# Cross-attention, self-attention and a top-2 mixture-of-experts layer

A Trainium2 kernel in raw Bass, and a series of changes to it. Each change is traced through the code, then its result is given.

The kernel handles 512 tokens as four tiles of 128, with every engine running its own instruction stream and semaphores ordering them. For attention, PE folds weight matrices from `squares`, writes score chunks to PSUM, ACT exponentiates them into `prob` with one sum per chunk in `lsum`, and DVE does maxima, normalisation and residual adds. For the ten experts, weights are split into high and low FP32R parts, and a software pipeline runs `hidden` on PE, Gelu on ACT, the low remainder `hlo` on DVE and `down` on PE. Eight `down` steps accumulate one expert into a pair of `OUT_BANK` banks, the pairs alternating between experts. `gather` on DVE multiplies a pair by the gate weights into `tmp` and adds `tmp` to `acc`, counted by `out_read` and `acc_add`.

## The inputs

The reference program's inputs, by name, type and shape:

~~~text
x: float32 [8, 64, 256]
ctx_1024: float32 [8, 1601, 256]
L0_xattn_Wq: float32 [256, 256]
L0_xattn_bq: float32 [256]
L0_xattn_Wk: float32 [256, 256]
L0_xattn_bk: float32 [256]
L0_xattn_Wv: float32 [256, 256]
L0_xattn_bv: float32 [256]
L0_xattn_Wo: float32 [256, 256]
L0_xattn_bo: float32 [256]
L0_attn_Wq: float32 [256, 256]
L0_attn_bq: float32 [256]
L0_attn_Wk: float32 [256, 256]
L0_attn_bk: float32 [256]
L0_attn_Wv: float32 [256, 256]
L0_attn_bv: float32 [256]
L0_ffn_centroids: float32 [8, 256]
L0_ffn_routing_bias: float32 [8]
L0_ffn_Wfc_r: float32 [8, 1024, 256]
L0_ffn_Wproj_r: float32 [8, 256, 1024]
L0_ffn_Wfc_sh: float32 [2, 1024, 256]
L0_ffn_Wproj_sh: float32 [2, 256, 1024]
~~~

## The kernel

This version passes the check below. Parts that the changes do not touch are left out, as marked.

~~~python
from contextlib import ExitStack
import concourse.bass as bass
from concourse import mybir
ALU = mybir.AluOpType
ACT = mybir.ActivationFunctionType
AX_X = mybir.AxisListType.X
F32 = mybir.dt.float32
F32R = mybir.dt.float32r
U32 = mybir.dt.uint32
P = 128
D = 256
C = D // P
B, SQ, KV = 8, 64, 1601
T = B // 2
N = B * SQ
F = 1024
J = F // P
SHARED, ROUTED, TOP = 2, 8, 2
E = SHARED + ROUTED
KT = -(-KV // P)
KREM = KV - (KT - 1) * P
BANK = 512
SCH = -(-KV // BANK)
TG = -(-KT // 4)
STEP_W = C * P + D
EPS = 1e-5
SCALE = 1.0 / 16.0
MASKED = -3.0e38
XWQT, XWKT, XWVT, XWO, AWQ, AWK, AWVT = range(7)
XBQ, XBK, XBV, ABQ, ABK, CENT = range(6)
NCOLS = CENT + ROUTED
def scols(ch):
    return slice(ch * BANK, min(KV, (ch + 1) * BANK))
def build(nc, x_d, ctx_d, ctxT_d, squares_d, cols_d, rows_d, experts_d, out_d):
    with ExitStack() as whole:
        def sb(name, shape, dt=F32, stack=whole):
            return stack.enter_context(nc.sbuf_tensor(name, shape, dt))
        def sem(name):
            return whole.enter_context(nc.semaphore(name))
# ... lines 40 to 43 left out
        sel = sb("sel", [E, E, P], F32R)
        cols = sb("cols", [P, C, NCOLS])
        rows = sb("rows", [P, 2 * D + ROUTED])
        vecs = sb("vecs", [P, 10])
        xs = sb("xs", [P, T, D])
        xn = sb("xn", [P, T, D])
        xT = sb("xT", [P, C, N])
        cq = sb("cq", [P, T])
        stats = sb("stats", [P, T, 6])
        mv = sb("mv", [P, T, 2])
        veps = sb("veps", [P, T])
        rstd = sb("rstd", [P, T])
        cmax = sb("cmax", [P, SCH])
        small = sb("small", [P, 8])
        nb = sb("nb", [P, 1])
        lsum = sb("lsum", [P, 2, SCH])
        linv = sb("linv", [P, 2])
        c2 = sb("c2", [P, 1])
        small2 = sb("small2", [P, 8])
        nb2 = sb("nb2", [P, 1])
        lsum2 = sb("lsum2", [P, 1])
        xh = sb("xh", [P, C, N], F32R)
        xl = sb("xl", [P, C, N], F32R)
        rz = sb("rz", [P, 2, T, ROUTED])
        sg = sb("sg", [P, 2, T, ROUTED])
        top8 = sb("top8", [P, T, 8])
        idx8 = sb("idx8", [P, T, 8], U32)
        idxf = sb("idxf", [P, T, TOP])
        hot = sb("hot", [P, TOP, T, ROUTED])
        gat = sb("gat", [P, TOP, T, ROUTED])
        g2 = sb("g2", [P, TOP, T])
# ... lines 75 to 79 left out
        with ExitStack() as phase1:
            ctx, ctxT = [None, None], [None, None]
            for i in range(2):
                ctx[i] = sb(f"ctx{i}", [P, 2, KT, D], F32, phase1)
                ctxT[i] = sb(f"ctxT{i}", [P, 2, C, KV], F32, phase1)
            squares = sb("squares", [P, 7, C, D], F32, phase1)
            aq = sb("aq", [P, C, D], F32, phase1)
            wvo = sb("wvo", [P, C, D], F32, phase1)
            a2 = sb("a2", [P, C, D], F32, phase1)
            bcast = sb("bcast", [P, 3, C, P], F32, phase1)
            qT = sb("qT", [P, C, N], F32, phase1)
            prob = sb("prob", [P, KV], F32, phase1)
            probT = sb("probT", [P, KT, P], F32, phase1)
            mix = sb("mix", [P, D], F32, phase1)
# ... lines 94 to 106 left out
        whi[1] = sb("whi1", [P, J, STEP_W], F32R)
        wlo[1] = sb("wlo1", [P, J, STEP_W], F32R)
        bc = sb("bc", [P, E, N])
        hraw = sb("hraw", [P, 2, N])
        hhi = sb("hhi", [P, 2, N], F32R)
        hlo = sb("hlo", [P, 2, N], F32R)
        acc = sb("acc", [P, C, N])
        tmp = sb("tmp", [P, C, N])
        psum = whole.enter_context(nc.psum_tensor("psum", [P, 8 * BANK], F32))
        def bank(b, lo=0, n=BANK):
            return psum[:, b * BANK + lo:b * BANK + lo + n]
        SC = 0
        PT = 4
        PO = 6
        MISC = 7
        x_in, query_squares_in, squares_in, cols_in, rows_in = (
            sem("x_in"), sem("query_squares_in"), sem("squares_in"), sem("cols_in"), sem("rows_in"))
        ctx_in = [sem("ctx0_in"), sem("ctx1_in")]
        ctxT_in = [sem("ctxT0_in"), sem("ctxT1_in")]
        raw_in = [sem("raw0_in"), sem("raw1_in")]
        consts = sem("consts")
        pool_own, dve_own, act_own = sem("pool_own"), sem("dve_own"), sem("act_own")
        bcast_ready = sem("bcast_ready")
        fold_ps, fold_act, fold_dve = sem("fold_ps"), sem("fold_act"), sem("fold_dve")
        var_ready, rstd_ready = sem("var_ready"), sem("rstd_ready")
        xn1_ready, xT_ps, xT_sb, q_ps, q_sb, cq_ps, cq_sb = (
            sem("xn1_ready"), sem("xT_ps"), sem("xT_sb"), sem("q_ps"), sem("q_sb"), sem("cq_ps"), sem("cq_sb"))
        scores_ps, nb_ready, exp_done = sem("scores_ps"), sem("nb_ready"), sem("exp_done")
        probT_ps, probT_act, probT_dve = sem("probT_ps"), sem("probT_act"), sem("probT_dve")
        pv_ps, mix_ready, mixT_ps, mixT_sb = sem("pv_ps"), sem("mix_ready"), sem("mixT_ps"), sem("mixT_sb")
        proj_ps, x1_ready, xn2_ready, xn2T_ps, xn2T_sb = (
            sem("proj_ps"), sem("x1_ready"), sem("xn2_ready"), sem("xn2T_ps"), sem("xn2T_sb"))
        tq_ps, tq_sb, c2_sb = sem("tq_ps"), sem("tq_sb"), sem("c2_sb")
        sc2_ps, sm_ready, nb2_ready, prob2_ready = (
            sem("sc2_ps"), sem("sm_ready"), sem("nb2_ready"), sem("prob2_ready"))
        v_ps, v_sb, prob2T_ps, prob2T_sb = sem("v_ps"), sem("v_sb"), sem("prob2T_ps"), sem("prob2T_sb")
        z_ps, x2_ready, xn3_ready, xn3T_ps, xn3T_sb = (
            sem("z_ps"), sem("x2_ready"), sem("xn3_ready"), sem("xn3T_ps"), sem("xn3T_sb"))
        xh_ready, xl_ready = sem("xh_ready"), sem("xl_ready")
        route_ps, rz_ready, sig_ready, gap_ready, gate_exp = (
            sem("route_ps"), sem("rz_ready"), sem("sig_ready"), sem("gap_ready"), sem("gate_exp"))
        comb_ready, combT_ps, combTh_ready, combTl_ready = (
            sem("comb_ready"), sem("combT_ps"), sem("combTh_ready"), sem("combTl_ready"))
        bc_ps, bc_sb = sem("bc_ps"), sem("bc_sb")
        whi_ready, wlo_ready = sem("whi_ready"), sem("wlo_ready")
        hidden_ps, gelu_done, hhi_ready, hlo_ready = (
            sem("hidden_ps"), sem("gelu_done"), sem("hhi_ready"), sem("hlo_ready"))
        down_ps, out_read = sem("down_ps"), sem("out_read")
        acc_add, accT_ps, y_ready, y_out = sem("acc_add"), sem("accT_ps"), sem("y_ready"), sem("y_out")
        PAIR = 2 * J
        TURNS = E // 2
        LEAD = 2
        WLEAD = J + LEAD
        H_BANK, OUT_BANK, BC_BANK = 0, 2, 6
        block = whole.enter_context(nc.Block())
        @block.sync
        def _(sp):
            sp.dma_start(xs[:, :, :], x_d.rearrange("(t p) d -> p t d", p=P)).then_inc(x_in, 16)
            sp.dma_start(squares[:, 0:2], squares_d[:, 0:2]).then_inc(query_squares_in, 16)
            sp.dma_start(cols[:, :, :], cols_d.rearrange("(c p) n -> p c n", p=P)).then_inc(cols_in, 16)
            for t in range(T):
                if t >= 2:
                    sp.wait_ge(scores_ps, SCH * (t - 1))
                sp.dma_start(ctxT[t % 2][:, :, :, :],
                             ctxT_d[2 * t:2 * t + 2].rearrange("b (c p) k -> p b c k", p=P)
                             ).then_inc(ctxT_in[t % 2], 16)
                if t == 0:
                    sp.dma_start(squares[:, 2:7], squares_d[:, 2:7]).then_inc(squares_in, 16)
                    sp.dma_start(rows[:, :], rows_d.partition_broadcast(P)).then_inc(rows_in, 16)
                if t >= 2:
                    sp.wait_ge(pv_ps, t - 1)
                for b in range(2):
                    sp.dma_start(ctx[t % 2][:, b, 0:KT - 1, :],
                                 ctx_d[2 * t + b, 0:(KT - 1) * P].rearrange("(k p) d -> p k d", p=P)
                                 ).then_inc(ctx_in[t % 2], 16)
                    sp.dma_start(ctx[t % 2][0:KREM, b, KT - 1, :],
                                 ctx_d[2 * t + b, (KT - 1) * P:KV]).then_inc(ctx_in[t % 2], 16)
            sp.dma_start(raw[0][:, :, :], experts_d[0]).then_inc(raw_in[0], 16)
            sp.wait_ge(pv_ps, T - 1)
            sp.wait_ge(scores_ps, SCH * (T - 1))
            sp.dma_start(raw[1][:, :, :], experts_d[1]).then_inc(raw_in[1], 16)
            with sp.Fori(1, TURNS) as i:
                sp.wait_ge(wlo_ready, i * PAIR - J)
                sp.dma_start(raw[0][:, :, :], experts_d[bass.ds(2 * i, 1)].rearrange("e p j w -> p (e j) w")
                             ).then_inc(raw_in[0], 16)
                sp.wait_ge(wlo_ready, i * PAIR)
                sp.dma_start(raw[1][:, :, :], experts_d[bass.ds(2 * i + 1, 1)].rearrange("e p j w -> p (e j) w")
                             ).then_inc(raw_in[1], 16)
            sp.wait_ge(y_ready, 2)
            sp.dma_start(out_d.rearrange("(t p) d -> p t d", p=P), xs[:, :, :]).then_inc(y_out, 16)
            sp.wait_ge(y_out, 16)
        @block.gpsimd
        def _(pool):
            own = [0]
            def link(ins):
                own[0] += 1
                ins.then_inc(pool_own, 1)
                pool.wait_ge(pool_own, own[0])
            pool.memset(neghalf[:, :], -0.5).then_inc(consts, 1)
            link(pool.memset(ident[:, :], 0.0))
            pool.affine_select(out=ident[:, :], in_=ident[:, :], compare_op=ALU.not_equal, fill=1.0, base=0,
                               pattern=[[-1, P]], channel_multiplier=1).then_inc(consts, 1)
            pool.memset(ones[:, :], 1.0).then_inc(consts, 1)
            link(pool.memset(mask[:, :], 0.0))
            link(pool.affine_select(out=mask[:, :], in_=mask[:, :], compare_op=ALU.is_ge, fill=MASKED, base=0,
                                    pattern=[[-1, P]], channel_multiplier=1))
            pool.memset(mask[SQ:P, 0:SQ], MASKED).then_inc(consts, 1)
            link(pool.memset(sel_f[:, :, :], 0.0))
            link(pool.affine_select(out=sel_f[:, :, :], in_=sel_f[:, :, :], compare_op=ALU.not_equal, fill=1.0,
                                    base=0, pattern=[[-1, E], [0, P]], channel_multiplier=1))
            pool.tensor_copy(sel[:, :, :], sel_f[:, :, :]).then_inc(consts, 1)
            pool.iota(iota8[:, :, :], pattern=[[0, T], [1, ROUTED]], base=0, channel_multiplier=0,
                      allow_small_or_imprecise_dtypes=True).then_inc(consts, 1)
            pool.memset(comb[:, :, 0:SHARED], 1.0).then_inc(consts, 1)
            pool.wait_ge(consts, 7)
            pool.wait_ge(var_ready, 1)
            pool.tensor_tensor(rstd[:, :], veps[:, :], neghalf[:, :], ALU.pow).then_inc(rstd_ready, 1)
            for t in range(T):
                for norm in range(2):
                    pool.wait_ge(var_ready, 2 + 2 * t + norm)
                    pool.tensor_tensor(rstd[:, t:t + 1], veps[:, t:t + 1], neghalf[:, t:t + 1], ALU.pow
                                       ).then_inc(rstd_ready, 1)
        @block.tensor
        def _(pe):
            def mm(out, lhsT, rhs, first, last):
                return pe.matmul(out, lhsT, rhs, start=first, stop=last)
            def fold(b, left, right):
                for m in range(C):
                    for k in range(C):
                        ins = mm(bank(b, m * D, D), squares[:, left, k, m * P:(m + 1) * P],
                                 squares[:, right, k, :], k == 0, k == C - 1)
                ins.then_inc(fold_ps, 1)
            def fold_vec(at, left, col):
                for m in range(C):
                    for k in range(C):
                        ins = mm(bank(3, D + at + m, 1), squares[:, left, k, m * P:(m + 1) * P],
                                 cols[:, k, col:col + 1], k == 0, k == C - 1)
                return ins
            def fold_dot(at, spread, col):
                for k in range(C):
                    ins = mm(bank(3, D + at, 1), bcast[:, spread, k, :], cols[:, k, col:col + 1],
                             k == 0, k == C - 1)
                return ins
            pe.wait_ge(query_squares_in, 16)
            fold(0, XWQT, XWKT)
            pe.wait_ge(cols_in, 16)
            fold_vec(0, XWKT, XBQ)
            fold_vec(2, XWQT, XBK)
            pe.wait_ge(bcast_ready, 3)
            fold_dot(4, 0, XBK).then_inc(fold_ps, 1)
            pe.wait_ge(consts, 7)
            pe.wait_ge(xn1_ready, T)
            for t in range(T):
                for c in range(C):
                    ins = pe.transpose(bank(PT + t // 2, (t % 2) * D + c * P, P),
                                       xn[:, t, c * P:(c + 1) * P], ident[:, :])
                if t % 2 == 1:
                    ins.then_inc(xT_ps, 1)
            pe.wait_ge(fold_act, 1)
# ... lines 266 to 279 left out
            ins.then_inc(cq_ps, 1)
            def scores(t, ch):
                if t == 0 and ch == 0:
                    pe.wait_ge(q_sb, 2)
                    pe.wait_ge(cq_sb, 1)
                if ch == 0:
                    pe.wait_ge(ctxT_in[t % 2], 16 * (t // 2 + 1))
                if t >= 1:
                    pe.wait_ge(exp_done, SCH * (t - 1) + ch + 1)
                s = scols(ch)
                for c in range(C):
                    for b in range(2):
                        ins = mm(psum[b * SQ:(b + 1) * SQ, s], qT[:, c, t * P + b * SQ:t * P + (b + 1) * SQ],
                                 ctxT[t % 2][:, b, c, s], c == 0, c == C - 1)
                ins.then_inc(scores_ps, 1)
            def transpose_probs(t, g):
                if g == 0:
                    pe.wait_ge(exp_done, SCH * (t + 1))
                n = TG * t + g
                if g % 2 == 0 and t >= 1 or g >= 2:
# ... lines 300 to 324 left out
            def chain_mixT(t):
                pe.wait_ge(mix_ready, t + 1)
                if t >= 1:
                    pe.wait_ge(xn3T_sb, t)
                for c in range(C):
                    ins = pe.transpose(bank(MISC, c * P, P), mix[:, c * P:(c + 1) * P], ident[:, :])
                ins.then_inc(mixT_ps, 1)
            def chain_proj(t):
                pe.wait_ge(mixT_sb, t + 1)
                if t == 0:
                    pe.wait_ge(fold_act, 2)
                for c in range(C):
                    ins = mm(bank(MISC, 0, D), mixT[:, c, :], wvo[:, c, :], c == 0, c == C - 1)
                ins.then_inc(proj_ps, 1)
            def chain_xn2T(t):
                pe.wait_ge(xn2_ready, t + 1)
                for c in range(C):
                    ins = pe.transpose(bank(MISC, c * P, P), xn[:, t, c * P:(c + 1) * P], ident[:, :])
                ins.then_inc(xn2T_ps, 1)
            def chain_tq(t):
                pe.wait_ge(xn2T_sb, t + 1)
                if t == 0:
                    pe.wait_ge(fold_act, 3)
                    pe.wait_ge(fold_dve, 3)
                for m in range(C):
                    for k in range(C):
                        mm(bank(MISC, m * P, P), a2[:, k, m * P:(m + 1) * P], xn2T[:, k, :],
                           k == 0, k == C - 1)
                for k in range(C):
                    ins = mm(bank(MISC, D, 1), xn2T[:, k, :], vecs[:, 7 + k:8 + k], k == 0, k == C - 1)
                ins.then_inc(tq_ps, 1)
            def chain_scores(t):
                pe.wait_ge(tq_sb, C * (t + 1))
                pe.wait_ge(c2_sb, t + 1)
                for c in range(C):
                    ins = mm(bank(MISC, 0, P), tq[:, c, :], xn2T[:, c, :], c == 0, c == C - 1)
                ins.then_inc(sc2_ps, 1)
            def chain_v(t):
                pe.wait_ge(sm_ready, t + 1)
                for c in range(C):
                    ins = mm(bank(MISC, 0, D), xn2T[:, c, :], squares[:, AWVT, c, :], c == 0, c == C - 1)
                ins.then_inc(v_ps, 1)
            def chain_prob2T(t):
                pe.wait_ge(prob2_ready, t + 1)
                pe.wait_ge(v_sb, t + 1)
                pe.transpose(bank(MISC, 0, P), prob2[:, :], ident[:, :]).then_inc(prob2T_ps, 1)
            def chain_z(t):
                pe.wait_ge(prob2T_sb, t + 1)
                mm(bank(MISC, 0, D), prob2T[:, :], v2[:, :], True, True).then_inc(z_ps, 1)
            def chain_xn3T(t):
                pe.wait_ge(xn3_ready, t + 1)
                for c in range(C):
                    ins = pe.transpose(bank(MISC, c * P, P), xn[:, t, c * P:(c + 1) * P], ident[:, :])
                ins.then_inc(xn3T_ps, 1)
            scores(0, 0)
            pe.wait_ge(squares_in, 16)
            pe.wait_ge(bcast_ready, 3)
            scores(0, 1)
            scores(0, 2)
            for m in range(C):
                for k in range(C):
                    ins = mm(bank(PT, m * D, D), squares[:, XWVT, k, m * P:(m + 1) * P],
                             squares[:, XWO, k, :], k == 0, k == C - 1)
            ins.then_inc(fold_ps, 1)
            for m in range(C):
                for k in range(C):
                    ins = mm(bank(PT + 1, m * D, D), squares[:, AWQ, k, m * P:(m + 1) * P],
                             squares[:, AWK, k, :], k == 0, k == C - 1)
            ins.then_inc(fold_ps, 1)
            for k in range(C):
                mm(bank(PO, 0, D), bcast[:, 1, k, :], squares[:, XWO, k, :], k == 0, k == C - 1)
            for m in range(C):
                for k in range(C):
                    mm(bank(PO, D + m, 1), squares[:, AWK, k, m * P:(m + 1) * P],
                       cols[:, k, ABQ:ABQ + 1], k == 0, k == C - 1)
                for k in range(C):
                    mm(bank(PO, D + 2 + m, 1), squares[:, AWQ, k, m * P:(m + 1) * P],
                       cols[:, k, ABK:ABK + 1], k == 0, k == C - 1)
            for k in range(C):
# ... lines 404 to 453 left out
            def hidden(g, s):
                w, j = (s // J) % 2, s % J
                h = bank(H_BANK + s % 2)
                parts = ((whi, xh), (whi, xl), (wlo, xh))
                for c in range(C):
                    for n, (wp, xp) in enumerate(parts):
                        ins = mm(h, wp[w][:, j, c * P:(c + 1) * P], xp[:, c, :],
                                 c == 0 and n == 0, c == C - 1 and n == len(parts) - 1)
                ins.then_inc(hidden_ps, 1)
            def down(s):
                w, j = (s // J) % 2, s % J
                parts = ((whi, hhi), (wlo, hhi), (whi, hlo))
                for n, (wp, hp) in enumerate(parts):
                    for m in range(C):
                        ins = mm(bank(OUT_BANK + 2 * w + m), wp[w][:, j, C * P + m * P:C * P + (m + 1) * P],
                                 hp[:, s % 2, :], j == 0 and n == 0, j == J - 1 and n == len(parts) - 1)
                ins.then_inc(down_ps, 1)
            pe.wait_ge(xl_ready, T)
            for g in range(LEAD):
                pe.wait_ge(wlo_ready, g + 1)
                hidden(g, g)
            pe.wait_ge(comb_ready, 1)
            for t in range(T):
                ins = pe.transpose(bank(BC_BANK + 1, t * P, P)[0:E, :], comb[:, t, :], ident[:, :])
            ins.then_inc(combT_ps, 1)
            pe.wait_ge(combTl_ready, 1)
            for e in range(E):
                if e >= 2:
                    pe.wait_ge(bc_sb, e - 1)
                mm(bank(BC_BANK + e % 2), sel[:, e, :], combTh[:, :], True, False)
                mm(bank(BC_BANK + e % 2), sel[:, e, :], combTl[:, :], False, True).then_inc(bc_ps, 1)
            def turn(i, last):
                for s in range(PAIR):
                    g = i * PAIR + s
                    pe.wait_ge(hlo_ready, g + 1)
                    if s % J == 0 and not (isinstance(i, int) and i == 0):
                        pe.wait_ge(out_read, 2 * i + s // J)
                    down(s)
                    if not last or s + LEAD < PAIR:
                        pe.wait_ge(gelu_done, g + 1)
                        pe.wait_ge(wlo_ready, g + LEAD + 1)
                        hidden(g + LEAD, s + LEAD)
            with pe.Fori(0, TURNS - 1) as i:
                turn(i, False)
            turn(TURNS - 1, True)
            pe.wait_ge(acc_add, E + 1)
            for t in range(T):
                for c in range(C):
                    ins = pe.transpose(bank(H_BANK + t // 2, (t % 2) * D + c * P, P),
                                       acc[:, c, t * P:(t + 1) * P], ident[:, :])
                if t % 2 == 1:
                    ins.then_inc(accT_ps, 1)
        @block.scalar
        def _(act):
# ... lines 508 to 516 left out
            for h in range(2):
                act.wait_ge(q_ps, h + 1)
                for c in range(C):
                    ins = act.activation(qT[:, c, 2 * h * P:2 * (h + 1) * P].rearrange("p (t n) -> p t n", t=2),
                                         bank(PO + h).rearrange("p (t c n) -> p t c n", t=2, c=C)[:, :, c, :],
                                         ACT.Identity, bias=vecs[:, c:c + 1])
                ins.then_inc(q_sb, 1)
            act.wait_ge(fold_ps, 3)
            act.activation(wvo[:, :, :].rearrange("p c d -> p (c d)"), bank(PT), ACT.Copy).then_inc(fold_act, 1)
            act.wait_ge(fold_ps, 4)
            act.activation(a2[:, :, :].rearrange("p c d -> p (c d)"), bank(PT + 1), ACT.Copy, scale=SCALE
                           ).then_inc(fold_act, 1)
            def exps(t, ch):
                act.wait_ge(nb_ready, t + 1)
                s = scols(ch)
                act.activation(prob[:, s], psum[:, s], ACT.Exp, bias=nb[:, :], accum_out=lsum[:, t % 2, ch:ch + 1]
                               ).then_inc(exp_done, 1)
            def probT_copy(t, g):
                act.wait_ge(probT_ps, TG * t + g + 1)
                act.activation(probT[:, 4 * g:4 * g + 4, :].rearrange("p k n -> p (k n)"), bank(PT + g % 2),
                               ACT.Copy).then_inc(probT_act, 1)
            def xn2T_copy(t):
                act.wait_ge(xn2T_ps, t + 1)
                act.activation(xn2T[:, :, :].rearrange("p c n -> p (c n)"), bank(MISC, 0, D), ACT.Copy
                               ).then_inc(xn2T_sb, 1)
            def tq_copy(t):
                act.wait_ge(tq_ps, t + 1)
                for c in range(C):
                    act.activation(tq[:, c, :], bank(MISC, c * P, P), ACT.Identity, bias=vecs[:, 5 + c:6 + c]
                                   ).then_inc(tq_sb, 1)
            def exp2(t):
                act.wait_ge(nb2_ready, t + 1)
                act.activation(prob2[:, :], sm[:, :], ACT.Exp, bias=nb2[:, :], accum_out=lsum2[:, :]
                               ).then_inc(prob2_ready, 1)
            def prob2T_copy(t):
                act.wait_ge(prob2T_ps, t + 1)
                act.activation(prob2T[:, :], bank(MISC, 0, P), ACT.Copy).then_inc(prob2T_sb, 1)
            def xn3T_copy(t):
                tok = slice(t * P, (t + 1) * P)
                act.wait_ge(xn3T_ps, t + 1)
                act.activation(xT[:, :, tok], bank(MISC, 0, D).rearrange("p (c n) -> p c n", c=C), ACT.Copy
                               ).then_inc(xn3T_sb, 1)
                act.wait_ge(xn3T_sb, t + 1)
                act.activation(xh[:, :, tok], xT[:, :, tok], ACT.Copy).then_inc(xh_ready, 1)
            def split_high(g, s):
                w, j = (s // J) % 2, s % J
                act.activation(whi[w][:, j, :], raw[w][:, j, :], ACT.Copy).then_inc(whi_ready, 1)
# ... lines 564 to 591 left out
            act.activation(g2[:, :, :].rearrange("p k t -> p (k t)"), g2[:, :, :].rearrange("p k t -> p (k t)"),
                           ACT.Exp).then_inc(gate_exp, 1)
            def stage(g, s):
                act.wait_ge(hidden_ps, g + 1)
                if not (isinstance(g, int) and g < 2):
                    act.wait_ge(hlo_ready, g - 1)
                act.activation(hraw[:, s % 2, :], bank(H_BANK + s % 2), ACT.Gelu).then_inc(gelu_done, 1)
                act.wait_ge(gelu_done, g + 1)
                if not (isinstance(g, int) and g < 2):
                    act.wait_ge(down_ps, g - 1)
                act.activation(hhi[:, s % 2, :], hraw[:, s % 2, :], ACT.Copy).then_inc(hhi_ready, 1)
# ... lines 603 to 611 left out
            def turn(i, last):
                for s in range(PAIR):
                    g = i * PAIR + s
                    if not last or s + LEAD < PAIR:
                        stage(g + LEAD, s + LEAD)
                    if not last or s + WLEAD < PAIR:
                        if (s + WLEAD) % J == 0:
                            w = ((s + WLEAD) // J) % 2
                            act.wait_ge(raw_in[w], 16 * (i + 2 - (0 if (s + WLEAD) >= PAIR else 1)))
                        split_high(g + WLEAD, s + WLEAD)
# ... lines 622 to 625 left out
        def _(dve):
            own = [0]
            def link(ins):
                own[0] += 1
                ins.then_inc(dve_own, 1)
                dve.wait_ge(dve_own, own[0])
            def norm(t, ready):
                link(dve.bn_stats(stats[:, t, :], xs[:, t, :]))
                link(dve.bn_aggr(mv[:, t, :], stats[:, t, :]))
                dve.tensor_scalar(veps[:, t:t + 1], mv[:, t, 1:2], EPS, None, ALU.add).then_inc(var_ready, 1)
                dve.wait_ge(rstd_ready, ready)
                return dve.tensor_scalar(xn[:, t, :], xs[:, t, :], mv[:, t, 0:1], rstd[:, t:t + 1],
                                         ALU.subtract, ALU.mult)
            dve.wait_ge(x_in, 16)
            for t in range(T):
                ins = dve.bn_stats(stats[:, t, :], xs[:, t, :])
# ... lines 642 to 644 left out
            link(ins)
            dve.tensor_scalar(veps[:, :], mv[:, :, 1], EPS, None, ALU.add).then_inc(var_ready, 1)
            dve.wait_ge(consts, 7)
            dve.wait_ge(cols_in, 16)
            for n, col in enumerate((XBQ, XBV, ABQ)):
                for c in range(C):
# ... lines 651 to 659 left out
            dve.wait_ge(cq_ps, 1)
            dve.tensor_scalar(cq[:, :], bank(0, 0, T), vecs[:, 4:5], None, ALU.add).then_inc(cq_sb, 1)
            def max_chunk(t, ch):
                dve.wait_ge(scores_ps, SCH * t + ch + 1)
                ins = dve.tensor_reduce(cmax[:, ch:ch + 1], psum[:, scols(ch)], AX_X, ALU.max)
                if ch == SCH - 1:
                    link(ins)
                    link(dve.tensor_reduce(small[:, 0:1], cmax[:, :], AX_X, ALU.max))
                    link(dve.tensor_tensor(small[:, 1:2], small[:, 0:1], cq[:, t:t + 1], ALU.add))
                    if t >= 1:
                        dve.wait_ge(exp_done, SCH * t)
                    dve.tensor_tensor(nb[:, :], cq[:, t:t + 1], small[:, 1:2], ALU.subtract).then_inc(nb_ready, 1)
            for ch in range(SCH - 1):
                max_chunk(0, ch)
            dve.wait_ge(fold_ps, 5)
            dve.wait_ge(rows_in, 16)
            dve.tensor_tensor(mix[:, :], bank(PO, 0, D), rows[:, 0:D], ALU.add).then_inc(fold_dve, 1)
            dve.tensor_scalar(vecs[:, 5:10], bank(PO, D, 5), SCALE, None, ALU.mult).then_inc(fold_dve, 1)
            dve.wait_ge(fold_dve, 2)
            for t in range(T):
                ins = dve.tensor_tensor(xs[:, t, :], xs[:, t, :], mix[:, :], ALU.add)
            link(ins)
            max_chunk(0, SCH - 1)
            def probT_copy(t, g):
                dve.wait_ge(probT_ps, TG * t + g + 1)
                if g == TG - 1:
                    ins = dve.tensor_copy(probT[0:KREM, KT - 1, :], bank(PT + g % 2, 0, P)[0:KREM, :])
                else:
                    ins = dve.tensor_copy(probT[:, 4 * g:4 * g + 4, :].rearrange("p k n -> p (k n)"),
                                          bank(PT + g % 2))
                ins.then_inc(probT_dve, 1)
            def mix_scale(t):
                dve.wait_ge(exp_done, SCH * (t + 1))
                link(dve.tensor_reduce(small[:, 2:3], lsum[:, t % 2, :], AX_X, ALU.add))
                link(dve.reciprocal(linv[:, 0:1], small[:, 2:3]))
                dve.wait_ge(pv_ps, t + 1)
                dve.tensor_scalar(mix[:, :], bank(PO, 0, D), linv[:, 0:1], None, ALU.mult).then_inc(mix_ready, 1)
            def mixT_copy(t):
                dve.wait_ge(mixT_ps, t + 1)
                dve.tensor_copy(mixT[:, :, :].rearrange("p c n -> p (c n)"), bank(MISC, 0, D)
                                ).then_inc(mixT_sb, 1)
            def x1_add(t):
                dve.wait_ge(proj_ps, t + 1)
                dve.tensor_tensor(xs[:, t, :], bank(MISC, 0, D), xs[:, t, :], ALU.add).then_inc(x1_ready, 1)
            def norm2(t):
                dve.wait_ge(x1_ready, t + 1)
                norm(t, 2 + 2 * t).then_inc(xn2_ready, 1)
            def c2_copy(t):
                dve.wait_ge(tq_ps, t + 1)
                dve.wait_ge(tq_sb, C * (t + 1))
                dve.tensor_scalar(c2[:, :], bank(MISC, D, 1), vecs[:, 9:10], None, ALU.add).then_inc(c2_sb, 1)
            def softmax2(t):
                dve.wait_ge(sc2_ps, t + 1)
                dve.wait_ge(c2_sb, t + 1)
                dve.tensor_tensor(sm[:, :], bank(MISC, 0, P), mask[:, :], ALU.add).then_inc(sm_ready, 1)
                dve.wait_ge(sm_ready, t + 1)
                link(dve.tensor_reduce(small2[:, 0:1], sm[:, :], AX_X, ALU.max))
                link(dve.tensor_tensor(small2[:, 1:2], small2[:, 0:1], c2[:, :], ALU.add))
                dve.tensor_tensor(nb2[:, :], c2[:, :], small2[:, 1:2], ALU.subtract).then_inc(nb2_ready, 1)
            def v_copy(t):
                dve.wait_ge(v_ps, t + 1)
                dve.tensor_tensor(v2[:, :], bank(MISC, 0, D), rows[:, D:2 * D], ALU.add).then_inc(v_sb, 1)
            def x2_add(t):
                dve.wait_ge(prob2_ready, t + 1)
                link(dve.reciprocal(linv[:, 1:2], lsum2[:, :]))
                dve.wait_ge(z_ps, t + 1)
                dve.scalar_tensor_tensor(xs[:, t, :], bank(MISC, 0, D), linv[:, 1:2], xs[:, t, :],
                                         ALU.mult, ALU.add).then_inc(x2_ready, 1)
                dve.wait_ge(x2_ready, t + 1)
                norm(t, 3 + 2 * t).then_inc(xn3_ready, 1)
                dve.wait_ge(xn3_ready, t + 1)
                link(dve.tensor_tensor(xs[:, t, :], xs[:, t, :], xn[:, t, :], ALU.add))
            def split_x(t):
                tok = slice(t * P, (t + 1) * P)
                dve.wait_ge(xh_ready, t + 1)
                dve.tensor_tensor(xl[:, :, tok], xT[:, :, tok], xh[:, :, tok].bitcast(F32), ALU.subtract
                                  ).then_inc(xl_ready, 1)
            def split_low(g, s):
                w, j = (s // J) % 2, s % J
                dve.wait_ge(whi_ready, g + 1)
                dve.tensor_tensor(wlo[w][:, j, :], raw[w][:, j, :], whi[w][:, j, :].bitcast(F32), ALU.subtract
                                  ).then_inc(wlo_ready, 1)
# ... lines 742 to 773 left out
            dve.tensor_tensor(rz[:, 1, :, :], zflat,
                              rows[:, 2 * D:2 * D + ROUTED].unsqueeze(1).to_broadcast([P, T, ROUTED]),
                              ALU.add).then_inc(rz_ready, 1)
            dve.wait_ge(sig_ready, 1)
            sgf = sg[:, :, :, :].rearrange("p a t e -> p (a t e)")
# ... lines 779 to 793 left out
            link(ins)
            link(dve.tensor_reduce(g2[:, :, :], gat[:, :, :, :], AX_X, ALU.add))
            link(dve.tensor_tensor(gm[:, 0, :], g2[:, 0, :], g2[:, 1, :], ALU.max))
            for k in range(TOP):
                ins = dve.tensor_tensor(g2[:, k, :], g2[:, k, :], gm[:, 0, :], ALU.subtract)
            ins.then_inc(gap_ready, 1)
            dve.wait_ge(gate_exp, 1)
            link(dve.tensor_tensor(gm[:, 0, :], g2[:, 0, :], g2[:, 1, :], ALU.add))
            link(dve.reciprocal(gm[:, 1, :], gm[:, 0, :]))
            for k in range(TOP):
                ins = dve.tensor_tensor(g2[:, k, :], g2[:, k, :], gm[:, 1, :], ALU.mult)
            link(ins)
            for k in range(TOP):
                ins = dve.tensor_tensor(gat[:, k, :, :], hot[:, k, :, :],
                                        g2[:, k, :].unsqueeze(2).to_broadcast([P, T, ROUTED]), ALU.mult)
            link(ins)
            dve.tensor_tensor(comb[:, :, SHARED:E], gat[:, 0, :, :], gat[:, 1, :, :], ALU.add
                              ).then_inc(comb_ready, 1)
            def stage(g, s):
                dve.wait_ge(hhi_ready, g + 1)
                dve.tensor_tensor(hlo[:, s % 2, :], hraw[:, s % 2, :], hhi[:, s % 2, :].bitcast(F32),
                                  ALU.subtract).then_inc(hlo_ready, 1)
            def gather(e, w, first=False):
                dve.wait_ge(down_ps, J * e + J)
                for m in range(C):
                    if isinstance(e, int):
                        weight = bc[:, e, :]
                    else:
                        weight = bc[:, bass.ds(e, 1), :].rearrange("p e n -> p (e n)")
                    ins = dve.tensor_tensor(tmp[:, m, :], bank(OUT_BANK + 2 * w + m), weight, ALU.mult)
                ins.then_inc(out_read, 1)
                dve.wait_ge(out_read, e + 1)
                dve.tensor_tensor(acc[:, :, :], acc[:, :, :], tmp[:, :, :], ALU.add).then_inc(acc_add, 1)
            dve.memset(acc[:, :, :], 0.0).then_inc(acc_add, 1)
            dve.wait_ge(combTh_ready, 1)
            dve.tensor_tensor(combTl[:, :], bank(BC_BANK + 1)[0:E, :], combTh[:, :].bitcast(F32), ALU.subtract
                              ).then_inc(combTl_ready, 1)
            for g in range(LEAD):
                stage(g, g)
                split_low(J + g, J + g)
            dve.wait_ge(bc_sb, E)
            dve.wait_ge(acc_add, 1)
            def turn(i, last):
                for s in range(PAIR):
                    g = i * PAIR + s
                    if not last or s + LEAD < PAIR:
                        stage(g + LEAD, s + LEAD)
                    if not last or s + WLEAD < PAIR:
                        split_low(g + WLEAD, s + WLEAD)
                    if s % J == J - 1:
                        dve.wait_ge(acc_add, 2 * i + s // J + 1)
                        gather(2 * i + s // J, s // J)
            with dve.Fori(0, TURNS - 1) as i:
                turn(i, False)
            turn(TURNS - 1, True)
            for h in range(2):
                dve.wait_ge(accT_ps, h + 1)
                dve.tensor_tensor(xs[:, 2 * h:2 * h + 2, :].rearrange("p t d -> p (t d)"), bank(H_BANK + h),
                                  xs[:, 2 * h:2 * h + 2, :].rearrange("p t d -> p (t d)"), ALU.add
                                  ).then_inc(y_ready, 1)
def kernel(**inputs):
    import numpy as np
    import concourse.bacc as bacc
    from concourse import mybir as mb
    from concourse.bass_utils import run_bass_kernel_spmd
    a = {k: np.asarray(v) for k, v in inputs.items()}
    def up(w):
        return w.reshape(-1, J, P, C, P).transpose(0, 4, 1, 3, 2).reshape(-1, P, J, C * P)
    def down(w):
        return w.reshape(-1, D, J, P).transpose(0, 3, 2, 1)
    squares = np.stack([a["L0_xattn_Wq"].T, a["L0_xattn_Wk"].T, a["L0_xattn_Wv"].T, a["L0_xattn_Wo"],
                        a["L0_attn_Wq"], a["L0_attn_Wk"], a["L0_attn_Wv"].T])
    arrays = {
        "x_in_dram": a["x"].reshape(N, D),
        "ctx_dram": a["ctx_1024"],
        "ctxT_dram": a["ctx_1024"].transpose(0, 2, 1),
        "squares_dram": squares.reshape(7, C, P, D).transpose(2, 0, 1, 3),
        "cols_dram": np.concatenate([np.stack([a["L0_xattn_bq"], a["L0_xattn_bk"], a["L0_xattn_bv"],
                                               a["L0_attn_bq"], a["L0_attn_bk"]]),
# ... lines 873 to 880 left out
    args = [nc.dram_tensor(k, v.shape, mb.dt.from_np(v.dtype), kind="ExternalInput").ap() for k, v in arrays.items()]
    out = nc.dram_tensor("out_dram", (N, D), mb.dt.float32, kind="ExternalOutput").ap()
# ... lines 883 to 886 left out
~~~

## The check

Each version is built for the chip and then run in the instruction-level simulator with its race detector on. The run must end, and the outputs must be finite and agree with the reference within bounds. A version can fail by a data race (a PSUM bank conflict among them), a semaphore race, a deadlock, NaN or inf, wrong values, a read of memory that it has not written, or a refusal by the build. The simulator fills memory that was never written with NaN and refuses most reads of bytes that still belong to an earlier tile.

## Change 1, to the kernel above

~~~diff
--- before.py
+++ after.py
@@ -56,7 +56,7 @@
         cmax = sb("cmax", [P, SCH])
         small = sb("small", [P, 8])
         nb = sb("nb", [P, 1])
-        lsum = sb("lsum", [P, 2, SCH])
+        lsum = sb("lsum", [P, SCH])
         linv = sb("linv", [P, 2])
         c2 = sb("c2", [P, 1])
         small2 = sb("small2", [P, 8])
@@ -119,8 +119,7 @@
         PT = 4
         PO = 6
         MISC = 7
-        x_in, query_squares_in, squares_in, cols_in, rows_in = (
-            sem("x_in"), sem("query_squares_in"), sem("squares_in"), sem("cols_in"), sem("rows_in"))
+        x_in, squares_in, cols_in, rows_in = sem("x_in"), sem("squares_in"), sem("cols_in"), sem("rows_in")
         ctx_in = [sem("ctx0_in"), sem("ctx1_in")]
         ctxT_in = [sem("ctxT0_in"), sem("ctxT1_in")]
         raw_in = [sem("raw0_in"), sem("raw1_in")]
@@ -162,7 +161,7 @@
         @block.sync
         def _(sp):
             sp.dma_start(xs[:, :, :], x_d.rearrange("(t p) d -> p t d", p=P)).then_inc(x_in, 16)
-            sp.dma_start(squares[:, 0:2], squares_d[:, 0:2]).then_inc(query_squares_in, 16)
+            sp.dma_start(squares[:, 0:2], squares_d[:, 0:2]).then_inc(squares_in, 16)
             sp.dma_start(cols[:, :, :], cols_d.rearrange("(c p) n -> p c n", p=P)).then_inc(cols_in, 16)
             for t in range(T):
                 if t >= 2:
@@ -247,7 +246,7 @@
                     ins = mm(bank(3, D + at, 1), bcast[:, spread, k, :], cols[:, k, col:col + 1],
                              k == 0, k == C - 1)
                 return ins
-            pe.wait_ge(query_squares_in, 16)
+            pe.wait_ge(squares_in, 16)
             fold(0, XWQT, XWKT)
             pe.wait_ge(cols_in, 16)
             fold_vec(0, XWKT, XBQ)
@@ -377,7 +376,7 @@
                     ins = pe.transpose(bank(MISC, c * P, P), xn[:, t, c * P:(c + 1) * P], ident[:, :])
                 ins.then_inc(xn3T_ps, 1)
             scores(0, 0)
-            pe.wait_ge(squares_in, 16)
+            pe.wait_ge(squares_in, 32)
             pe.wait_ge(bcast_ready, 3)
             scores(0, 1)
             scores(0, 2)
@@ -529,7 +528,7 @@
             def exps(t, ch):
                 act.wait_ge(nb_ready, t + 1)
                 s = scols(ch)
-                act.activation(prob[:, s], psum[:, s], ACT.Exp, bias=nb[:, :], accum_out=lsum[:, t % 2, ch:ch + 1]
+                act.activation(prob[:, s], psum[:, s], ACT.Exp, bias=nb[:, :], accum_out=lsum[:, ch:ch + 1]
                                ).then_inc(exp_done, 1)
             def probT_copy(t, g):
                 act.wait_ge(probT_ps, TG * t + g + 1)
@@ -690,7 +689,7 @@
                 ins.then_inc(probT_dve, 1)
             def mix_scale(t):
                 dve.wait_ge(exp_done, SCH * (t + 1))
-                link(dve.tensor_reduce(small[:, 2:3], lsum[:, t % 2, :], AX_X, ALU.add))
+                link(dve.tensor_reduce(small[:, 2:3], lsum[:, :], AX_X, ALU.add))
                 link(dve.reciprocal(linv[:, 0:1], small[:, 2:3]))
                 dve.wait_ge(pv_ps, t + 1)
                 dve.tensor_scalar(mix[:, :], bank(PO, 0, D), linv[:, 0:1], None, ALU.mult).then_inc(mix_ready, 1)
~~~

The change drops `query_squares_in`, lets both `squares` loads increment `squares_in` with PE waiting for 16 and later 32, and gives `lsum` one row of SCH sums for all tiles. Two things are to be checked: whether `squares_in` at 16 means `squares[:, 0:2]` has landed when `fold` reads it, and whether `mix_scale(t)` has read `lsum` before `exps` of tile t + 1 writes it.

Both loads into `squares` now add 16 to `squares_in`, 32 in all. SP issues the load of `squares[:, 2:7]` at `t == 0`, after the loads of `cols` and `ctxT[0]` and with no wait in between, so both can be in flight while PE stands at `pe.wait_ge(squares_in, 16)`. The Trainium skill's page on DMA says that up to 16 engines each post +1 independently, and that two DMAs in flight on one semaphore can fill each other's count. Eight engines that have finished both loads give 16 while the other eight have posted nothing. PE then enters `fold(0, XWQT, XWKT)` with part of `squares[:, 0:2]` still missing.

`exps` of tile t + 1 waits for `nb_ready` at t + 2, raised in `max_chunk`, which waits for `scores_ps` and `exp_done`. The reduction of `lsum` in `mix_scale(t)` raises only `dve_own`, so the single row is a second fault if DVE calls `mix_scale(t)` after that `max_chunk`, an order that the left-out lines decide. It needs tile 1, whose scores PE computes after this `fold`; the ambiguous wait on `squares_in` is met first.

Verdict: it fails with a semaphore race.

Result: the version failed with a semaphore race.

~~~text
SemaphoreRace: PE (I-162) waits for semaphore $101 squares_in >= 16, which can be met by SP (I-53) (incremented it to 16) and also by SP (I-56) (incremented it to 32): on hardware the wait may pass after either.
~~~

## Change 2, to the kernel above

~~~diff
--- before.py
+++ after.py
@@ -813,8 +813,9 @@
                 dve.wait_ge(hhi_ready, g + 1)
                 dve.tensor_tensor(hlo[:, s % 2, :], hraw[:, s % 2, :], hhi[:, s % 2, :].bitcast(F32),
                                   ALU.subtract).then_inc(hlo_ready, 1)
-            def gather(e, w, first=False):
+            def gather(e, w):
                 dve.wait_ge(down_ps, J * e + J)
+                dve.wait_ge(acc_add, e + 1)
                 for m in range(C):
                     if isinstance(e, int):
                         weight = bc[:, e, :]
@@ -822,9 +823,11 @@
                         weight = bc[:, bass.ds(e, 1), :].rearrange("p e n -> p (e n)")
                     ins = dve.tensor_tensor(tmp[:, m, :], bank(OUT_BANK + 2 * w + m), weight, ALU.mult)
                 ins.then_inc(out_read, 1)
-                dve.wait_ge(out_read, e + 1)
+                dve.wait_ge(out_read, e + 3)
                 dve.tensor_tensor(acc[:, :, :], acc[:, :, :], tmp[:, :, :], ALU.add).then_inc(acc_add, 1)
-            dve.memset(acc[:, :, :], 0.0).then_inc(acc_add, 1)
+            dve.memset(tmp[:, :, :], 0.0).then_inc(acc_add, 1)
+            dve.memset(acc[:, 0, :], 0.0).then_inc(out_read, 1)
+            dve.memset(acc[:, 1, :], 0.0).then_inc(out_read, 1)
             dve.wait_ge(combTh_ready, 1)
             dve.tensor_tensor(combTl[:, :], bank(BC_BANK + 1)[0:E, :], combTh[:, :].bitcast(F32), ALU.subtract
                               ).then_inc(combTl_ready, 1)
@@ -832,7 +835,7 @@
                 stage(g, g)
                 split_low(J + g, J + g)
             dve.wait_ge(bc_sb, E)
-            dve.wait_ge(acc_add, 1)
+            dve.wait_ge(out_read, 2)
             def turn(i, last):
                 for s in range(PAIR):
                     g = i * PAIR + s
@@ -841,7 +844,6 @@
                     if not last or s + WLEAD < PAIR:
                         split_low(g + WLEAD, s + WLEAD)
                     if s % J == J - 1:
-                        dve.wait_ge(acc_add, 2 * i + s // J + 1)
                         gather(2 * i + s // J, s // J)
             with dve.Fori(0, TURNS - 1) as i:
                 turn(i, False)
~~~

The change zeroes `tmp` under `acc_add` and the halves of `acc` under `out_read`, raises the DVE waits on `out_read` by two, and moves the `acc_add` wait into `gather`. Two things are to be checked: whether `gather` has read a pair of `OUT_BANK` banks before `down` overwrites it, and whether the zeroing of `tmp` and `acc` finishes before `gather` uses each.

`down` for expert e starts at slot 8e (J = 8) and writes the banks that expert e - 2 used. The two memsets of `acc` put 2 into `out_read`, so PE's wait for `2 * i + s // J`, which is e, covers only gathers 0 to e - 3. PE also passes `pe.wait_ge(hlo_ready, g + 1)`, here 8e + 1, raised by `stage(8e)`, which DVE issues at step 8e - 2. `gather(e - 2)` comes at step 8e - 9, and DVE leaves its `out_read` wait, here e + 1, only once its last multiply is complete, with the other ahead of it in a strict FIFO (the Trainium skill, PSUM page). The banks have been read.

The memset of `tmp` makes `acc_add` 1 and each add gives one more. `gather(e)` waits for e + 1, so the zeroing and every earlier add are finished before `tmp` is written. `dve.wait_ge(out_read, 2)` holds the turns until both halves of `acc` are zero. PE's closing wait for `E + 1` still finds 1 + 10.

Verdict: it passes the check.

Result: the version passed the check.

## Change 3, on top of change 2

~~~diff
--- before.py
+++ after.py
@@ -486,8 +486,8 @@
                 for s in range(PAIR):
                     g = i * PAIR + s
                     pe.wait_ge(hlo_ready, g + 1)
-                    if s % J == 0 and not (isinstance(i, int) and i == 0):
-                        pe.wait_ge(out_read, 2 * i + s // J)
+                    if s % J == 0:
+                        pe.wait_ge(out_read, 2 * i + s // J + 1)
                     down(s)
                     if not last or s + LEAD < PAIR:
                         pe.wait_ge(gelu_done, g + 1)
@@ -813,9 +813,8 @@
                 dve.wait_ge(hhi_ready, g + 1)
                 dve.tensor_tensor(hlo[:, s % 2, :], hraw[:, s % 2, :], hhi[:, s % 2, :].bitcast(F32),
                                   ALU.subtract).then_inc(hlo_ready, 1)
-            def gather(e, w):
+            def gather(e, w, first=False):
                 dve.wait_ge(down_ps, J * e + J)
-                dve.wait_ge(acc_add, e + 1)
                 for m in range(C):
                     if isinstance(e, int):
                         weight = bc[:, e, :]
@@ -835,7 +834,7 @@
                 stage(g, g)
                 split_low(J + g, J + g)
             dve.wait_ge(bc_sb, E)
-            dve.wait_ge(out_read, 2)
+            dve.wait_ge(acc_add, 1)
             def turn(i, last):
                 for s in range(PAIR):
                     g = i * PAIR + s
~~~

The change makes PE wait for one more `out_read` count, at every expert, removes the `acc_add` wait from `gather`, and puts `acc_add` in place of `out_read` before the turns. Two things are to be checked: whether the add into `acc` has finished reading `tmp` before the next `gather` overwrites it, and whether PE's `out_read` count covers the last read of the banks `down` reuses.

The add of `gather(e - 1)` is issued at DVE step 8e - 1, and `gather(e)` at step 8e + 7 opens with `dve.wait_ge(down_ps, J * e + J)`, a wait for 8e + 8. PE's `down` at slot 8e + 7 gives that count, after passing `pe.wait_ge(hlo_ready, g + 1)` at 8e + 8. `stage(8e + 7)` raises that, issued by DVE at step 8e + 5, behind the add. VectorE's queue is strict FIFO, so the add is through with `tmp` and `acc` when the count returns by way of PE. For `gather(0)`, `dve.wait_ge(acc_add, 1)` covers the memset of `tmp`, and its wait for `out_read` at 3 contains both memsets of `acc`.

Expert e reuses the banks of expert e - 2. PE waits for `out_read` at e + 1: 2 from the memsets plus e - 1 gathers, numbers 0 to e - 2. Those gathers, and the DVE steps ahead of them, need no PE step later than slot 8e - 1, so no circle forms. Experts 0 and 1 wait for 1 and 2, which the memsets supply.

Verdict: it passes the check.

Result: the version passed the check.

## Change 4, on top of change 3

~~~diff
--- before.py
+++ after.py
@@ -486,8 +486,8 @@
                 for s in range(PAIR):
                     g = i * PAIR + s
                     pe.wait_ge(hlo_ready, g + 1)
-                    if s % J == 0:
-                        pe.wait_ge(out_read, 2 * i + s // J + 1)
+                    if s % J == 0 and not (isinstance(i, int) and i == 0):
+                        pe.wait_ge(out_read, 2 * i + s // J)
                     down(s)
                     if not last or s + LEAD < PAIR:
                         pe.wait_ge(gelu_done, g + 1)
@@ -843,6 +843,7 @@
                     if not last or s + WLEAD < PAIR:
                         split_low(g + WLEAD, s + WLEAD)
                     if s % J == J - 1:
+                        dve.wait_ge(acc_add, 2 * i + s // J + 1)
                         gather(2 * i + s // J, s // J)
             with dve.Fori(0, TURNS - 1) as i:
                 turn(i, False)
~~~

The change returns PE's `out_read` wait before `down` to `2 * i + s // J`, skipped for a literal first turn, and adds a DVE wait on `acc_add` before each `gather`. Two things are to be checked: whether each add into `acc` has finished with `tmp` before the next `gather` writes it, and whether the `OUT_BANK` banks that `down` overwrites have already been read by `gather`.

`dve.wait_ge(acc_add, 2 * i + s // J + 1)` asks for e + 1 directly before `gather(e)`. The memset of `tmp` gives 1 and the adds of gathers 0 to e - 1 give e, all issued earlier on DVE, so the wait is reachable and passes only when every one of them is complete. For e = 9 it needs 10. The multiplies that write `tmp` stand behind it. `acc` is safe as well: `gather(0)` waits for `out_read` at 3, the two memsets of `acc` and its own multiply, before its add.

PE's wait for `out_read` is e again, and 2 of that count are memsets, so it stands for gathers 0 to e - 3. Expert 2 shows it: the memsets alone satisfy its 2. Yet `down` at slot 16 also waits for `hlo_ready` at 17, from `stage(16)`, issued at DVE step 14. `gather(0)` is at step 7, and DVE gets past its wait for `out_read` at 3 only after the banks were read. In general the steps are 8e - 2 and 8e - 9, so `gather(e - 2)` always precedes.

Verdict: it passes the check.

Result: the version passed the check.

## Change 5, to the kernel above

~~~diff
--- before.py
+++ after.py
@@ -247,7 +247,7 @@
                     ins = mm(bank(3, D + at, 1), bcast[:, spread, k, :], cols[:, k, col:col + 1],
                              k == 0, k == C - 1)
                 return ins
-            pe.wait_ge(query_squares_in, 16)
+            pe.wait_ge(squares_in, 16)
             fold(0, XWQT, XWKT)
             pe.wait_ge(cols_in, 16)
             fold_vec(0, XWKT, XBQ)
~~~

The change makes PE wait on `squares_in` instead of `query_squares_in` before the first `fold`, leaving the loads and their increments as they are. Two things are to be checked: whether `squares_in` can reach 16 without needing any progress from PE, and whether `squares[:, 0:2]` is known to have landed when `fold(0, XWQT, XWKT)` reads it.

SP issues the loads of `xs`, `squares[:, 0:2]`, `cols` and `ctxT[0]`, then at `t == 0` the load of `squares[:, 2:7]`, which adds 16 to `squares_in`. The waits in SP's loop stand under `if t >= 2`, so this load starts without any signal from PE. It is the load that raises `squares_in`, and 16 is its full count.

`fold(0, XWQT, XWKT)` reads indices 0 and 1, which the earlier load brings. In both loads the slowest dimension is the 128 partitions, in the tile and in DRAM, where `transpose(2, 0, 1, 3)` puts P first. By the Trainium skill's page on DMA each is therefore spread over k = 16 engines, through SP's one ring on each. An engine consumes its ring in order, and its +1 is a strongly ordered write that lands only after every earlier write from that engine. Sixteen counts from the later load mean that all sixteen engines have posted, each after its share of `squares[:, 0:2]` landed. `fold` reads complete weights, and the later `pe.wait_ge(squares_in, 16)` is already met.

Verdict: it passes the check.

Result: the version passed the check.
